# Splitting the group LayerNorm between ScalarE and VectorE in the two dense phases, and moving the group stores and the transposed-row saves to the ScalarE DMA queue

A Trainium2 kernel in raw Bass, reviewed for correctness before it was run.

## The reference

~~~python
import numpy as np
import jax
import jax.numpy as jnp
def _softmax(x, axis=-1):
    return jax.nn.softmax(x, axis=axis)
def _gelu(x):
    return jax.nn.gelu(x, approximate=True)
def _silu(x):
    return jax.nn.silu(x)
def _sigmoid(x):
    return jax.nn.sigmoid(x)
def _layernorm(x, axis=-1, eps=1e-05):
    m = jnp.mean(x, axis=axis, keepdims=True)
    v = jnp.var(x, axis=axis, keepdims=True)
    return (x - m) / jnp.sqrt(v + eps)
def _scatter_add(tgt, idx, src, axis=0):
    return tgt.at[idx].add(src)
def _segment_sum(src, seg, n):
    return jax.ops.segment_sum(src, seg, n)
kernel_name = 'mk_gnn_resnorm_d2_gnn_r64_bcba51'
def setup_inputs(seed: int=0):
    np.random.seed(seed)
    _w = jnp.asarray
    def _rec_inputs():
        import jax
        import jax.numpy as jnp
        _gk = jax.random.key(seed)
        x = -0.000202 + 1 * jax.random.normal(jax.random.fold_in(_gk, 1), (100000, 128), jnp.float32)
        src = jax.random.randint(jax.random.fold_in(_gk, 2), (25000,), 0, 100000, jnp.int32)
        dst = jax.random.randint(jax.random.fold_in(_gk, 3), (25000,), 0, 100000, jnp.int32)
        _o = jnp.argsort(dst, stable=True)
        src = src[_o]
        dst = dst[_o]
        edge_attr_50 = jax.random.uniform(jax.random.fold_in(_gk, 13), (25000, 50), jnp.float32, 0.0, 1)
        edge_weight = jax.random.uniform(jax.random.fold_in(_gk, 15), (25000,), jnp.float32, 0.0, 0.999998)
        return (x, src, dst, edge_attr_50, edge_weight)
    x, src, dst, edge_attr_50, edge_weight = _rec_inputs()
    def _L0_gnn_setup():
        import jax, jax.numpy as jnp
        import numpy as np
        N = 50000
        E = 12500
        D_NODE = 128
        D_MSG = 64
        R = 50
        H = 4
        C = D_MSG // H
        def _segment_softmax(alpha, seg, num_segments):
            amax = jax.ops.segment_max(alpha, seg, num_segments=num_segments)
            amax = jnp.where(jnp.isfinite(amax), amax, 0.0)
            ex = jnp.exp(alpha - amax[seg])
            den = jax.ops.segment_sum(ex, seg, num_segments=num_segments)
            return ex / den[seg]
        key = jax.random.key(seed)
        ks = jax.random.split(key, 16)
        s = 0.05
        inp = {'x': jax.random.normal(ks[0], (N, D_NODE), dtype=jnp.float32), 'edge_attr': jax.random.uniform(ks[1], (E, R), dtype=jnp.float32), 'edge_index': jax.random.randint(ks[2], (2, E), 0, N, dtype=jnp.int64), 'batch': jnp.zeros((N,), dtype=jnp.int64), 'W_n2m': jax.random.normal(ks[3], (D_NODE, D_MSG), dtype=jnp.float32) * s, 'W_edge': jax.random.normal(ks[4], (R, D_MSG), dtype=jnp.float32) * s, 'W_q': jax.random.normal(ks[5], (D_MSG, D_MSG), dtype=jnp.float32) * s, 'b_q': jnp.zeros((D_MSG,), dtype=jnp.float32), 'W_k': jax.random.normal(ks[6], (D_MSG, D_MSG), dtype=jnp.float32) * s, 'b_k': jnp.zeros((D_MSG,), dtype=jnp.float32), 'W_v': jax.random.normal(ks[7], (D_MSG, D_MSG), dtype=jnp.float32) * s, 'b_v': jnp.zeros((D_MSG,), dtype=jnp.float32), 'W_e': jax.random.normal(ks[8], (D_MSG, D_MSG), dtype=jnp.float32) * s, 'W_skip': jax.random.normal(ks[9], (D_MSG, D_MSG), dtype=jnp.float32) * s, 'b_skip': jnp.zeros((D_MSG,), dtype=jnp.float32), 'W_beta': jax.random.normal(ks[10], (3 * D_MSG, 1), dtype=jnp.float32) * s, 'W_m2n': jax.random.normal(ks[11], (D_MSG, D_NODE), dtype=jnp.float32) * s}
        return inp
    _L0_gnn_all = _L0_gnn_setup()
    _L0_gnn_in = {k: v for k, v in _L0_gnn_all.items() if k in ('W_n2m', 'W_edge', 'W_q', 'b_q', 'W_k', 'b_k', 'W_v', 'b_v', 'W_e', 'W_skip', 'b_skip', 'W_beta', 'W_m2n')}
    del _L0_gnn_all
    def _L1_gnn_setup():
        import jax, jax.numpy as jnp
        import numpy as np
        N_NODES = 50000
        N_EDGES = 10000
        D_IN = 128
        D_HID = 128
        key = jax.random.key(seed)
        ks = jax.random.split(key, 7)
        X = jax.random.normal(ks[0], (N_NODES, D_IN), dtype=jnp.float32)
        w1 = jax.random.normal(ks[1], (D_IN, D_HID), dtype=jnp.float32) * 0.05
        w2 = jax.random.normal(ks[2], (D_IN, D_HID), dtype=jnp.float32) * 0.05
        b = jax.random.normal(ks[3], (D_HID,), dtype=jnp.float32) * 0.05
        edge_weight = jax.random.uniform(ks[4], (N_EDGES,), dtype=jnp.float32)
        edge_src = jax.random.randint(ks[5], (N_EDGES,), 0, N_NODES, dtype=jnp.int32)
        edge_dst = jax.random.randint(ks[6], (N_EDGES,), 0, N_NODES, dtype=jnp.int32)
        return {'X': X, 'w1': w1, 'w2': w2, 'b': b, 'edge_weight': edge_weight, 'edge_src': edge_src, 'edge_dst': edge_dst}
    _L1_gnn_all = _L1_gnn_setup()
    _L1_gnn_in = {k: v for k, v in _L1_gnn_all.items() if k in ('w1', 'w2', 'b')}
    del _L1_gnn_all
    return {'x': x, 'src': src, 'dst': dst, 'edge_attr_50': edge_attr_50, 'edge_weight': edge_weight, 'L0_gnn_W_n2m': _L0_gnn_in['W_n2m'], 'L0_gnn_W_edge': _L0_gnn_in['W_edge'], 'L0_gnn_W_q': _L0_gnn_in['W_q'], 'L0_gnn_b_q': _L0_gnn_in['b_q'], 'L0_gnn_W_k': _L0_gnn_in['W_k'], 'L0_gnn_b_k': _L0_gnn_in['b_k'], 'L0_gnn_W_v': _L0_gnn_in['W_v'], 'L0_gnn_b_v': _L0_gnn_in['b_v'], 'L0_gnn_W_e': _L0_gnn_in['W_e'], 'L0_gnn_W_skip': _L0_gnn_in['W_skip'], 'L0_gnn_b_skip': _L0_gnn_in['b_skip'], 'L0_gnn_W_beta': _L0_gnn_in['W_beta'], 'L0_gnn_W_m2n': _L0_gnn_in['W_m2n'], 'L1_gnn_w1': _L1_gnn_in['w1'], 'L1_gnn_w2': _L1_gnn_in['w2'], 'L1_gnn_b': _L1_gnn_in['b']}
def reference(x, src, dst, edge_attr_50, edge_weight, L0_gnn_W_n2m, L0_gnn_W_edge, L0_gnn_W_q, L0_gnn_b_q, L0_gnn_W_k, L0_gnn_b_k, L0_gnn_W_v, L0_gnn_b_v, L0_gnn_W_e, L0_gnn_W_skip, L0_gnn_b_skip, L0_gnn_W_beta, L0_gnn_W_m2n, L1_gnn_w1, L1_gnn_w2, L1_gnn_b):
    import jax
    import jax.numpy as jnp
    def _L0_gnn_ref(x, edge_attr, edge_index, batch, W_n2m, W_edge, W_q, b_q, W_k, b_k, W_v, b_v, W_e, W_skip, b_skip, W_beta, W_m2n):
        import jax, jax.numpy as jnp
        import numpy as np
        N = 50000
        E = 12500
        D_NODE = 128
        D_MSG = 64
        R = 50
        H = 4
        C = D_MSG // H
        def _segment_softmax(alpha, seg, num_segments):
            amax = jax.ops.segment_max(alpha, seg, num_segments=num_segments)
            amax = jnp.where(jnp.isfinite(amax), amax, 0.0)
            ex = jnp.exp(alpha - amax[seg])
            den = jax.ops.segment_sum(ex, seg, num_segments=num_segments)
            return ex / den[seg]
        src, dst = (edge_index[0], edge_index[1])
        n = x.shape[0]
        xm = x @ W_n2m
        e = edge_attr @ W_edge
        q = (xm @ W_q + b_q).reshape(n, H, C)
        k = (xm @ W_k + b_k).reshape(n, H, C)
        v = (xm @ W_v + b_v).reshape(n, H, C)
        ee = (e @ W_e).reshape(-1, H, C)
        k_e = k[src] + ee
        alpha = jnp.sum(q[dst] * k_e, axis=-1) / jnp.sqrt(jnp.float32(C))
        alpha = _segment_softmax(alpha, dst, n)
        msg = (v[src] + ee) * alpha[..., None]
        out = jax.ops.segment_sum(msg, dst, num_segments=n).reshape(n, H * C)
        x_r = xm @ W_skip + b_skip
        beta = jax.nn.sigmoid(jnp.concatenate([out, x_r, out - x_r], axis=-1) @ W_beta)
        out = beta * x_r + (1.0 - beta) * out
        return out @ W_m2n
    def _L1_gnn_ref(X, w1, w2, b, edge_weight, edge_src, edge_dst):
        import jax, jax.numpy as jnp
        import numpy as np
        N_NODES = 50000
        N_EDGES = 10000
        D_IN = 128
        D_HID = 128
        X0 = jnp.einsum('ab,bc->ac', X, w1)
        X1 = jnp.einsum('ab,bc->ac', X, w2)
        msgs = X1[edge_src] * edge_weight[:, None]
        agg = jax.ops.segment_sum(msgs, edge_dst, num_segments=X.shape[0])
        return jax.nn.relu(X0 + agg + b)
    edge_index = jnp.stack([src, dst])
    batch0 = jnp.zeros((100000,), jnp.int32)
    x = _layernorm(x + _L0_gnn_ref(x, edge_attr_50, edge_index, batch0, L0_gnn_W_n2m, L0_gnn_W_edge, L0_gnn_W_q, L0_gnn_b_q, L0_gnn_W_k, L0_gnn_b_k, L0_gnn_W_v, L0_gnn_b_v, L0_gnn_W_e, L0_gnn_W_skip, L0_gnn_b_skip, L0_gnn_W_beta, L0_gnn_W_m2n), axis=-1)
    x = _layernorm(x + _L1_gnn_ref(x, L1_gnn_w1, L1_gnn_w2, L1_gnn_b, edge_weight, src, dst), axis=-1)
    return x
_drawn_inputs = setup_inputs
def setup_inputs(seed=0):
    import zlib
    import numpy as np
    out = dict(_drawn_inputs(seed))
    spreads = {'L0_gnn_b_q': (0.0, 0.8),
     'L0_gnn_b_k': (0.0, 2.0),
     'L0_gnn_b_v': (0.0, 2.0),
     'L0_gnn_b_skip': (0.0, 0.409)}
    factors = {'edge_attr_50': 8.0,
     'L0_gnn_W_edge': 8.0,
     'L0_gnn_W_q': 8.0,
     'L0_gnn_W_k': 28.834,
     'L0_gnn_W_v': 9.287,
     'L0_gnn_W_e': 7.247,
     'L0_gnn_W_beta': 8.0}
    for name, (base, spread) in spreads.items():
        noise = np.random.default_rng([zlib.crc32(name.encode()), seed]).standard_normal(out[name].shape)
        drawn = base * np.exp(spread * noise) if base else spread * noise
        out[name] = jnp.asarray(drawn.astype(out[name].dtype))
    for name, factor in factors.items():
        out[name] = (out[name] * factor).astype(out[name].dtype)
    return out
~~~

## The kernel before

This version passed the check below.

Parts that the change does not touch are left out, as marked.

~~~python
from contextlib import ExitStack
import concourse.bass as bass
from concourse import mybir
F32 = mybir.dt.float32
BF16 = mybir.dt.bfloat16
I32 = mybir.dt.int32
ALU = mybir.AluOpType
ACT = mybir.ActivationFunctionType
AX_X = mybir.AxisListType.X
P = 128
D = 128
DM = 64
R = 50
H = 4
C = DM // H
NJ = 4
GN = NJ * P
U = 4
EPS = 1e-5
FAR = 1e38
TOP = 88.0
QSCALE = 1.0 / C ** 0.5
def wait(eng, sem, value):
    if not (isinstance(value, int) and value <= 0):
        eng.wait_ge(sem, value)
def live(k, lag, n):
    return not isinstance(k, int) or 0 <= k - lag < n
def back(k, u, it, lag):
    return k - lag, (u - lag) % U, it + (u - lag) // U
def run_steps(eng, n, lag, step):
    for u in range(U):
        step(u, u, 0)
# ... lines 33 to 37 left out
def gnn_kernel(nc, x, xT, src, dst, ea, ew, w_n2mT, w_edgeT, w_q, b_q, w_k, b_k, w_v, b_v,
               w_e, w_skip, b_skip, w_beta, w_m2n, w_1, w_2, b_1, out):
    N = x.shape[0]
    E = src.shape[1]
    T = -(-E // (P * U)) * U
    EP = P * T
    G = -(-N // (GN * U)) * U
    assert G == T and G * GN - N < GN and EP - E < T
    VLAST = T - (EP - E)
    h_tab = nc.dram_tensor("h_tab", (N, D), F32, kind="Internal").ap()
    hd_scr = nc.dram_tensor("hd_scr", (T, P, D), F32, kind="Internal").ap()
    dst_s = nc.dram_tensor("dst_s", (1, EP + 2), I32, kind="Internal").ap()
    ea_s = nc.dram_tensor("ea_s", (EP, R), F32, kind="Internal").ap()
    ea_t = ea_s.rearrange("(p t) r -> p t r", p=P)
    with ExitStack() as ctx:
        def sb(name, shape, dt=F32):
            return ctx.enter_context(nc.sbuf_tensor(name, shape, dt))
        def sem(name):
            return ctx.enter_context(nc.semaphore(name))
        pt = ctx.enter_context(nc.psum_tensor("pt", [P, 2, 512], F32))
        pk = ctx.enter_context(nc.psum_tensor("pk", [P, 2, 512], F32))
        pd = ctx.enter_context(nc.psum_tensor("pd", [P, 2, NJ, 256], F32))
# ... lines 60 to 79 left out
        ring_d = pair[:, :, 0:D]
        ring_c = pair[:, :, D:2 * D]
        ring_e = sb("ring_e", [P, 2, D])
        ring_f = sb("ring_f", [P, 2, D])
# ... lines 84 to 89 left out
        xgT = sb("xgT", [P, 2, GN])
        hpre = sb("hpre", [P, 2, GN])
        hout = sb("hout", [P, 2, GN])
        idx2 = sb("idx2", [P, U, 2], I32)
        em = sb("em", [P, 2, NJ])
        ep = sb("ep", [P, 2, NJ])
        beta = sb("beta", [P, 2, NJ])
        stats = sb("stats", [P, 2, NJ, 6])
        mv = sb("mv", [P, 2, NJ, 2])
        lv = sb("lv", [P, 2, NJ])
        rs = sb("rs", [P, 2, NJ])
        ident = sb("ident", [P, P])
        a_kv = sb("a_kv", [P, 2 * DM])
        a_q = sb("a_q", [P, DM])
        b_kvq = sb("b_kvq", [R + 1, 3 * DM])
        w_sx = sb("w_sx", [P, 2 * D + 1])
        r_o = sb("r_o", [DM, 2 * D + 1])
        r_c = sb("r_c", [DM, D + 1])
        ones3 = sb("ones3", [3, P], BF16)
        bias3 = sb("bias3", [3, 3 * D + 1], BF16)
        w1_sb = sb("w1_sb", [P, D])
        w2_sb = sb("w2_sb", [P, D])
        n2mT = hpre[0:DM, 0, 0:D]
        kvq_w = hpre[0:DM, 0, D:D + 3 * DM]
        e_w = hpre[0:DM, 0, 320:384]
        skip_w = hpre[0:DM, 0, 384:448]
        edgeT = hpre[0:DM, 0, 448:448 + R]
        m2n_w = hpre[0:DM, 1, 0:D]
        beta_w = hpre[0:DM, 1, 128:131]
        bskip = hpre[0:DM, 1, 132:133]
        wnsT = hpre[0:DM, 1, 136:264]
        brow = hout[0:1, 0, 0:3 * D + 1]
        brow_r = hout[0:1, 1, 0:3 * D + 1]
# ... lines 123 to 130 left out
        zrows = big[0:EP - E, 0:R]
        sum_a = hpre[:, 0, 0:D]
        sum_b = hpre[:, 0, D:2 * D]
        keepT = hpre[:, 0, 2 * D:3 * D]
        cumT = hpre[:, 1, 0:P + 1]
        carm = sb("carm", [P, H])
        carn = sb("carn", [P, DM + H])
        carg = cdec[:, 0, 0:D]
        S = {n: sem(n) for n in (
            "w_in", "pad_in", "edge_in", "edge_in2", "padded", "id0", "id1", "fills", "gp_fill", "wprod", "wcopy",
            "rows", "rows_in", "dsteps",
            "idx_a", "t_a", "xsT_a", "kv_a", "q_a", "v_a", "pr_a", "al_a",
            "mm_d1", "cl_d1", "em_d1", "ep_d1", "be_d1", "pre_d1", "bn_d1", "mv_d1", "lv_d1", "rs_d1", "out_d1",
            "sc", "sc_pe", "sc_act", "sc_pool",
            "o_b1", "os_b1", "t_b1", "oT_b1", "mm_b1", "cl_b1", "em_b1", "xb_b1", "ep_b1", "be_b1", "pre_b1", "bn_b1",
            "mv_b1", "lv_b1", "rs_b1", "h_b1", "idx_b1",
            "idx_b2", "agg_b2", "t_d2", "hT_d2", "mm_d2", "u_d2", "bn_d2", "mv_d2", "lv_d2", "rs_d2", "out_d2",
            "ag_c", "t_c", "tc_c", "mm_c", "u_c", "bn_c", "mv_c", "lv_c", "rs_c", "z_c", "idx_c")}
        ring = {n: [sem(f"{n}{u}") for u in range(U)] for n in (
            "xs_in", "xd_in", "ea_in", "xg_in", "xgT_in", "xdT_mv", "h_st",
            "xl_in", "hd_st", "h_sc", "hs_in", "hg_in", "z_st", "hd_in", "z_sc")}
        last = T // U * 16
        n0 = N - GN
        def node0(g):
            return n0 if isinstance(g, int) and g == G - 1 else g * GN
        def rows_of(tab, g):
            b = node0(g)
            if isinstance(b, int):
                return tab[b:b + GN, :].rearrange("(p j) f -> p (j f)", j=NJ)
            return tab[bass.ds(b, GN), :].rearrange("(p j) f -> p (j f)", j=NJ)
        block = ctx.enter_context(nc.Block())
        @block.sync
        def _(sp):
# ... lines 164 to 169 left out
            for to, of in loads:
                sp.dma_start(to, of).then_inc(S["w_in"], 16)
            sp.dma_start(brow[0:1, 2 * D + 1:3 * D + 1], b_1).then_inc(S["w_in"], 16)
            sp.wait_ge(S["padded"], 1)
# ... lines 174 to 192 left out
            def step_a(k, u, it):
                if live(k, 0, T):
                    wait(sp, S["t_a"], k - U + 1)
                    sp.dma_start(ea_in[:, u, :], ea_t[:, k, :] if isinstance(k, int)
                                 else ea_t[:, bass.ds(k, 1), :].rearrange("p a r -> p (a r)"))\
                        .then_inc(ring["ea_in"][u], 16)
                    wait(sp, S["pre_d1"], k - U + 1)
                    sp.dma_start(xg[:, u, :], rows_of(x, k)).then_inc(ring["xg_in"][u], 16)
                    wait(sp, S["mm_d1"], k - 1)
                    sp.dma_start(xgT[:, u % 2, :], xT[k, :, :] if isinstance(k, int)
                                 else xT[bass.ds(k, 1), :, :].rearrange("a p n -> (a p) n"))\
                        .then_inc(ring["xgT_in"][u], 16)
                if live(k, 2, T):
                    j, ju, _ = back(k, u, it, 2)
                    wait(sp, S["xsT_a"], j + 1)
                    sp.dma_start(xdT_all[:, j, :] if isinstance(j, int)
                                 else xdT_all[:, bass.ds(j, 1), :].rearrange("p a n -> p (a n)"),
                                 ring_c[:, ju % 2, :]).then_inc(ring["xdT_mv"][ju], 16)
                    wait(sp, S["out_d1"], j + 1)
                    if isinstance(j, int) and j == G - 1:
                        for q in range(U):
                            sp.wait_ge(ring["h_st"][q], last - (16 if q == ju else 0))
                    sp.dma_start(rows_of(h_tab, j), hout[:, j % 2 if isinstance(j, int) else ju % 2, :])\
                        .then_inc(ring["h_st"][ju], 16)
            run_steps(sp, T, 2, step_a)
            for q in range(U):
                sp.wait_ge(ring["xdT_mv"][q], last)
            def step_b1(k, u, it):
                if live(k, 0, T):
                    if isinstance(k, int) and k < U:
                        sp.wait_ge(S["t_a"], T)
                    wait(sp, S["mm_b1"], k - U + 1)
                    sp.dma_start(ring_a[:, u, :], xdT_all[:, k, :] if isinstance(k, int)
                                 else xdT_all[:, bass.ds(k, 1), :].rearrange("p a n -> p (a n)"))\
                        .then_inc(ring["xl_in"][u], 16)
                if live(k, 3, T):
                    j, ju, _ = back(k, u, it, 3)
                    wait(sp, S["h_b1"], j + 1)
                    sp.dma_start(hd_scr[j, :, :] if isinstance(j, int)
                                 else hd_scr[bass.ds(j, 1), :, :].rearrange("a p n -> (a p) n"),
                                 ring_b[:, ju, :]).then_inc(ring["hd_st"][ju], 16)
            run_steps(sp, T, 3, step_b1)
            def step_b2(k, u, it):
                if live(k, 0, G):
                    wait(sp, S["u_d2"], k - U + 1)
                    sp.dma_start(xg[:, u, :], rows_of(h_tab, k)).then_inc(ring["hg_in"][u], 16)
                if live(k, 3, G):
                    j, ju, _ = back(k, u, it, 3)
                    wait(sp, S["out_d2"], j + 1)
                    if isinstance(j, int) and j == G - 1:
                        for q in range(U):
                            sp.wait_ge(ring["z_st"][q], last - (16 if q == ju else 0))
                    sp.dma_start(rows_of(out, j), hout[:, ju % 2, :]).then_inc(ring["z_st"][ju], 16)
            for q in range(U):
                sp.wait_ge(ring["h_sc"][q], last)
                sp.wait_ge(ring["hd_st"][q], last)
            run_steps(sp, G, 3, step_b2)
            def step_c(k, u, it):
                if live(k, 0, T):
                    wait(sp, S["u_c"], k - U + 1)
                    sp.dma_start(ring_a[:, u, :], hd_scr[k, :, :] if isinstance(k, int)
                                 else hd_scr[bass.ds(k, 1), :, :].rearrange("a p n -> (a p) n"))\
                        .then_inc(ring["hd_in"][u], 16)
            sp.wait_ge(S["agg_b2"], T)
            run_steps(sp, T, 0, step_c)
            for q in range(U):
                sp.wait_ge(ring["z_st"][q], last)
                sp.wait_ge(ring["z_sc"][q], last)
        @block.gpsimd
        def _(gp):
# ... lines 263 to 267 left out
            top_row = gp.to_reg(N - 1)
            def step_a(k, u, it):
                wait(gp, S["t_a"], k - U + 1)
                gp.tensor_copy(idx2[:, u, :], gidx[:, k, :] if isinstance(k, int)
# ... lines 272 to 282 left out
            gp.tensor_tensor(vh, vh, alpha[:, H - 1, :].rearrange("p (a t) -> p a t", a=1).to_broadcast([P, C, T]),
                             ALU.mult).then_inc(S["sc_pool"], 1)
            for q in range(U):
                gp.wait_ge(ring["h_st"][q], last)
            def step_b1(k, u, it):
                wait(gp, ring["h_sc"][u], 16 * it)
                gp.tensor_copy(idx2[:, u, 0:1], sidx[:, k:k + 1] if isinstance(k, int)
                               else sidx[:, bass.ds(k, 1)]).then_inc(S["idx_b1"], 1)
                wait(gp, S["idx_b1"], k + 1)
                wait(gp, S["h_b1"], k + 1)
# ... lines 293 to 298 left out
            for q in range(U):
                gp.wait_ge(ring["h_sc"][q], last)
            def step_b2(k, u, it):
                if isinstance(k, int) and k < U:
                    gp.wait_ge(S["mm_b1"], T)
                wait(gp, S["agg_b2"], k - U + 1)
                gp.tensor_copy(idx2[:, u, 0:1], gidx[:, k, 0:1] if isinstance(k, int)
                               else gidx[:, bass.ds(k, 1), 0:1].rearrange("p a i -> p (a i)"))\
                    .then_inc(S["idx_b2"], 1)
                wait(gp, S["idx_b2"], k + 1)
                gp.wait_ge(S["dsteps"], 1)
                gp.indirect_dma_start(out=ring_a[:, u, :], out_offset=None, in_=h_tab[:, :],
# ... lines 311 to 313 left out
            for q in range(U):
                gp.wait_ge(ring["z_st"][q], last)
                gp.wait_ge(ring["hs_in"][q], last)
            def step_c(k, u, it):
                wait(gp, ring["z_sc"][u], 16 * it)
                gp.tensor_copy(idx2[:, u, 0:1], sidx[:, k:k + 1] if isinstance(k, int)
                               else sidx[:, bass.ds(k, 1)]).then_inc(S["idx_c"], 1)
                wait(gp, S["idx_c"], k + 1)
                wait(gp, S["z_c"], k + 1)
# ... lines 323 to 329 left out
        def _(pe):
# ... lines 331 to 339 left out
            pe.wait_ge(S["id1"], 1)
            def step_a(k, u, it):
                if live(k, 0, T):
                    wait(pe, ring["xs_in"][u], 16 * (it + 1))
                    wait(pe, ring["xd_in"][u], 16 * (it + 1))
                    wait(pe, ring["ea_in"][u], 16 * (it + 1))
                    wait(pe, S["xsT_a"], k - 1)
                    pe.transpose(pt[:, u % 2, 0:P], ring_a[:, u, :], ident[:, :])
                    pe.transpose(pt[:, u % 2, P:2 * P], ring_b[:, u, :], ident[:, :])
                    pe.transpose(pt[0:R, u % 2, 2 * P:3 * P], ea_in[:, u, :], ident[:, :]).then_inc(S["t_a"], 1)
                    wait(pe, ring["xgT_in"][u], 16 * (it + 1))
                    wait(pe, S["pre_d1"], k - 1)
                    for j in range(NJ):
                        o = pd[:, u % 2, j, 0:D + 1]
                        pe.matmul(o, ones3[:, :], bias3[:, 0:D + 1], start=True, stop=False)
                        mm = pe.matmul(o, xgT[:, u % 2, j * P:(j + 1) * P], w_sx[:, 0:D + 1],
                                       start=False, stop=True)
                    mm.then_inc(S["mm_d1"], 1)
                if live(k, 1, T):
                    j, ju, _ = back(k, u, it, 1)
                    wait(pe, S["xsT_a"], j + 1)
                    wait(pe, S["v_a"], j - 1)
                    wait(pe, S["pr_a"], j - 1)
# ... lines 363 to 377 left out
            def step_b1(k, u, it):
# ... lines 379 to 384 left out
                if live(k, 1, T):
                    j, ju, itj = back(k, u, it, 1)
                    wait(pe, ring["xl_in"][ju], 16 * (itj + 1))
                    wait(pe, S["oT_b1"], j + 1)
                    wait(pe, S["pre_b1"], j - 1)
# ... lines 390 to 395 left out
            pe.wait_ge(S["pre_b1"], T)
            def step_b2(k, u, it):
                if live(k, 0, G):
                    wait(pe, ring["hg_in"][u], 16 * (it + 1))
                    wait(pe, S["hT_d2"], k - 1)
                    for j in range(NJ):
                        mm = pe.transpose(pt[:, u % 2, j * P:(j + 1) * P], xg[:, u, j * D:(j + 1) * D], ident[:, :])
                    mm.then_inc(S["t_d2"], 1)
                if live(k, 1, G):
                    g, gu, _ = back(k, u, it, 1)
                    wait(pe, S["hT_d2"], g + 1)
                    wait(pe, S["u_d2"], g - 1)
                    for j in range(NJ):
                        o = pk[:, gu % 2, j * D:(j + 1) * D]
                        pe.matmul(o, ones3[:, :], bias3[:, 2 * D + 1:3 * D + 1], start=True, stop=False)
                        mm = pe.matmul(o, xgT[:, gu % 2, j * P:(j + 1) * P], w1_sb[:, :], start=False, stop=True)
                    mm.then_inc(S["mm_d2"], 1)
            run_steps(pe, G, 1, step_b2)
            pe.wait_ge(S["u_d2"], G)
            pe.wait_ge(S["sc"], 7)
            pe.transpose(pt[:, 0, 0:P], sum_a, ident[:, :])
# ... lines 417 to 436 left out
        def inv_std(act, mean_var, log_v, r, mv_sem, lv_sem, rs_sem, j):
            wait(act, mv_sem, j + 1)
            act.activation(log_v, mean_var, ACT.Ln, bias=eps_c[:, 0:1]).then_inc(lv_sem, 1)
            wait(act, lv_sem, j + 1)
            act.activation(r, log_v, ACT.Exp, scale=-0.5).then_inc(rs_sem, 1)
        def exp_minus(act, e, logit, cl_sem, em_sem, j):
            act.activation(e, logit, ACT.Relu, bias=top_c[:, 0:1]).then_inc(cl_sem, 1)
            wait(act, cl_sem, j + 1)
            act.activation(e, e, ACT.Exp, bias=top_c[:, 0:1], scale=-1.0).then_inc(em_sem, 1)
        eps_c = sb("eps_c", [P, 1])
        top_c = sb("top_c", [P, 1])
        @block.scalar
        def _(act):
# ... lines 450 to 453 left out
            act.wait_ge(S["wprod"], 2)
            act.activation(b_kvq[0:R, 0:DM], pk[0:R, 1, 0:DM], ACT.Copy)
            act.activation(b_kvq[0:R, DM:2 * DM], pk[0:R, 1, 0:DM], ACT.Copy)
            act.wait_ge(S["wprod"], 3)
            act.activation(wnsT, pt[0:DM, 0, 0:P], ACT.Copy).then_inc(S["wcopy"], 1)
            act.wait_ge(S["wprod"], 4)
            act.activation(w_sx[:, 0:D + 1], pt[:, 1, 0:D + 1], ACT.Copy).then_inc(S["wcopy"], 1)
            act.wait_ge(S["id1"], 1)
            act.activation(w_sx[:, D + 1:2 * D + 1], ident[:, :], ACT.Copy).then_inc(S["wcopy"], 1)
            def step_a(k, u, it):
                if live(k, 0, T):
                    wait(act, S["t_a"], k + 1)
                    wait(act, S["kv_a"], k - 1)
                    if live(k, 2, T):
                        _, su, sit = back(k, u, it, 2)
                        wait(act, ring["xdT_mv"][su], 16 * (sit + 1))
                    act.activation(pair[:, u % 2, :], pt[:, u % 2, 0:2 * P], ACT.Copy)
                    act.activation(ring_e[0:R, u % 2, :], pt[0:R, u % 2, 2 * P:3 * P], ACT.Copy)\
                        .then_inc(S["xsT_a"], 1)
                    wait(act, S["mm_d1"], k + 1)
                    wait(act, S["pre_d1"], k - 1)
                    exp_minus(act, em[:, u % 2, :], pd[:, u % 2, :, D], S["cl_d1"], S["em_d1"], k)
                if live(k, 1, T):
                    j, ju, _ = back(k, u, it, 1)
                    inv_std(act, mv[:, ju % 2, :, 1], lv[:, ju % 2, :], rs[:, ju % 2, :],
                            S["mv_d1"], S["lv_d1"], S["rs_d1"], j)
                    wait(act, S["kv_a"], j + 1)
                    wait(act, S["pr_a"], j - 1)
                    kv = pk[:, ju % 2, DM:2 * DM].rearrange("p (h c) -> p h c", h=H)
                    vo = val[:, :, :, j] if isinstance(j, int) else \
                        val[:, :, :, bass.ds(j, 1)].rearrange("p h c a -> p h (c a)")
                    act.activation(vo, kv, ACT.Copy).then_inc(S["v_a"], 1)
                    act.activation(q_sb[:, ju % 2, :], pk[:, ju % 2, 2 * DM:3 * DM], ACT.Copy).then_inc(S["q_a"], 1)
            run_steps(act, T, 1, step_a)
            act.wait_ge(S["sc"], 3)
            act.activation(decay[:, :, :], decay[:, :, :], ACT.Exp).then_inc(S["sc_act"], 1)
            act.activation(alpha[:, :, :], alpha[:, :, :], ACT.Exp).then_inc(S["sc_act"], 1)
            def step_b1(k, u, it):
                if live(k, 0, T):
                    wait(act, S["t_b1"], k + 1)
                    wait(act, S["mm_b1"], k - 1)
                    act.activation(ring_d[0:DM, u % 2, :], pt[0:DM, u % 2, 0:P], ACT.Copy).then_inc(S["oT_b1"], 1)
                if live(k, 1, T):
                    j, ju, _ = back(k, u, it, 1)
                    wait(act, S["mm_b1"], j + 1)
                    wait(act, S["pre_b1"], j - 1)
                    exp_minus(act, em[:, ju % 2, 0:1], pk[:, ju % 2, D:D + 1], S["cl_b1"], S["em_b1"], j)
                    act.activation(ring_c[:, ju % 2, :], pk[:, ju % 2, D + 1:2 * D + 1], ACT.Copy)\
                        .then_inc(S["xb_b1"], 1)
                if live(k, 2, T):
                    j, ju, _ = back(k, u, it, 2)
                    inv_std(act, mv[:, ju % 2, 0, 1:2], lv[:, ju % 2, 0:1], rs[:, ju % 2, 0:1],
                            S["mv_b1"], S["lv_b1"], S["rs_b1"], j)
            run_steps(act, T, 2, step_b1)
            def step_b2(k, u, it):
                if live(k, 0, G):
                    wait(act, S["t_d2"], k + 1)
                    wait(act, S["mm_d2"], k - 1)
                    act.activation(xgT[:, u % 2, :], pt[:, u % 2, :], ACT.Copy).then_inc(S["hT_d2"], 1)
                    wait(act, ring["hs_in"][u], 16 * (it + 1))
                    if isinstance(k, int):
                        ao, es = agg[:, :, k], ew_t[:, k:k + 1]
                    else:
                        ao, es = agg[:, :, bass.ds(k, 1)].rearrange("p f a -> p (f a)"), ew_t[:, bass.ds(k, 1)]
                    act.activation(ao, ring_a[:, u, :], ACT.Copy, scale=es).then_inc(S["agg_b2"], 1)
                if live(k, 2, G):
                    j, ju, _ = back(k, u, it, 2)
                    inv_std(act, mv[:, ju % 2, :, 1], lv[:, ju % 2, :], rs[:, ju % 2, :],
                            S["mv_d2"], S["lv_d2"], S["rs_d2"], j)
            run_steps(act, T, 2, step_b2)
            def step_c(k, u, it):
                if live(k, 0, T):
                    wait(act, S["t_c"], k + 1)
                    wait(act, S["mm_c"], k - 1)
                    act.activation(xgT[:, u % 2, 0:2 * P], pt[:, u % 2, 0:2 * P], ACT.Copy).then_inc(S["tc_c"], 1)
                if live(k, 2, T):
                    j, ju, _ = back(k, u, it, 2)
                    inv_std(act, mv[:, ju % 2, 0, 1:2], lv[:, ju % 2, 0:1], rs[:, ju % 2, 0:1],
                            S["mv_c"], S["lv_c"], S["rs_c"], j)
            run_steps(act, T, 2, step_c)
        @block.vector
        def _(dve):
            chain = [0]
            s_ch = sem("chain")
            def link(ins):
                chain[0] += 1
                ins.then_inc(s_ch, 1)
                dve.wait_ge(s_ch, chain[0])
            dve.memset(b_kvq[:, :], 0.0)
# ... lines 543 to 575 left out
            dve.tensor_copy(gidx[:, :, 1], clip)
            dve.tensor_scalar(far[:, :], same[:, :], -1.0, FAR, ALU.add, ALU.mult)
            link(dve.scalar_tensor_tensor(out=d_f[1], in0=nend, scalar=float(N), in1=d_f[0], op0=ALU.mult, op1=ALU.add))
            dve.tensor_copy(sidx[:, :], d_f[1])
            dve.tensor_tensor_scan(pfar[:, :], far[:, :], far[:, :], 0.0, ALU.min, ALU.min)\
                .then_inc(S["dsteps"], 1)
            dve.tensor_copy(em[:, 0, 0:1], ones_t[:, 0:1]).then_inc(S["wcopy"], 1)
            def row_stats(pieces, ju, n):
                for i in range(n):
                    ins = dve.bn_stats(stats[:, ju % 2, i, :], pieces(i))
                return ins
            def mean_var(ju, n):
                for i in range(n):
                    ins = dve.bn_aggr(mv[:, ju % 2, i, :], stats[:, ju % 2, i, :])
                return ins
            def normalise(to, pieces, ju, n):
                for i in range(n):
                    ins = dve.tensor_scalar(to(i), pieces(i), mv[:, ju % 2, i, 0:1], rs[:, ju % 2, i:i + 1],
                                            ALU.subtract, ALU.mult)
                return ins
            def step_a(k, u, it):
                if live(k, 1, T):
                    j, ju, _ = back(k, u, it, 1)
                    wait(dve, S["q_a"], j + 1)
                    dve.scalar_tensor_tensor(out=prod[:, ju % 2, :], in0=pk[:, ju % 2, 0:DM], scalar=QSCALE,
                                             in1=q_sb[:, ju % 2, :], op0=ALU.mult, op1=ALU.mult).then_inc(S["pr_a"], 1)
                    wait(dve, S["pr_a"], j + 1)
                    ao = alpha[:, :, j:j + 1] if isinstance(j, int) else alpha[:, :, bass.ds(j, 1)]
                    dve.reduce_sum(ao, prod[:, ju % 2, :].rearrange("p (h c) -> p h c", h=H), AX_X)\
                        .then_inc(S["al_a"], 1)
                if live(k, 0, T):
                    wait(dve, S["em_d1"], k + 1)
                    dve.tensor_scalar(ep[:, u % 2, :], em[:, u % 2, :], 1.0, None, ALU.add).then_inc(S["ep_d1"], 1)
                    wait(dve, S["ep_d1"], k + 1)
                    dve.reciprocal(beta[:, u % 2, :], ep[:, u % 2, :]).then_inc(S["be_d1"], 1)
                    wait(dve, S["be_d1"], k + 1)
                    wait(dve, ring["xg_in"][u], 16 * (it + 1))
                    wait(dve, S["out_d1"], k - 1)
                    for j in range(NJ):
                        ins = dve.scalar_tensor_tensor(
                            out=hpre[:, u % 2, j * D:(j + 1) * D], in0=pd[:, u % 2, j, 0:D],
                            scalar=beta[:, u % 2, j:j + 1], in1=xg[:, u, j * D:(j + 1) * D],
                            op0=ALU.mult, op1=ALU.add)
                    ins.then_inc(S["pre_d1"], 1)
                    wait(dve, S["pre_d1"], k + 1)
                    row_stats(lambda i: hpre[:, u % 2, i * D:(i + 1) * D], u, NJ).then_inc(S["bn_d1"], 1)
                    wait(dve, S["bn_d1"], k + 1)
                if live(k, 1, T):
                    j, ju, itj = back(k, u, it, 1)
                    wait(dve, S["rs_d1"], j + 1)
                    if live(j, 2, T):
                        _, su, sit = back(j, ju, itj, 2)
                        wait(dve, ring["h_st"][su], 16 * (sit + 1))
                    normalise(lambda i: hout[:, ju % 2, i * D:(i + 1) * D],
                              lambda i: hpre[:, ju % 2, i * D:(i + 1) * D], ju, NJ).then_inc(S["out_d1"], 1)
                if live(k, 0, T):
                    mean_var(u, NJ).then_inc(S["mv_d1"], 1)
            run_steps(dve, T, 1, step_a)
            dve.wait_ge(S["v_a"], T)
            dve.wait_ge(S["al_a"], T)
            for h in range(H):
                ins = dve.tensor_tensor_scan(rmax[:, h, 1:T + 1], far[:, :], alpha[:, h, :], -FAR, ALU.add, ALU.max)
            link(ins)
            dve.tensor_copy(sum_a[:, 0:H], rmax[:, :, T])
            dve.tensor_copy(sum_b[:, 0:H], pfar[:, T - 1:T].to_broadcast([P, H])).then_inc(S["sc"], 1)
# ... lines 641 to 682 left out
            dve.tensor_tensor_scan(cumT[0:DM + H, 1:P + 1], keepT[0:DM + H, :], pt[0:DM + H, 0, 0:P], 0.0,
                                   ALU.mult, ALU.add).then_inc(S["sc"], 1)
            dve.wait_ge(S["sc_pe"], 4)
            link(dve.tensor_copy(carn[:, :], pt[:, 1, 0:DM + H]))
# ... lines 687 to 696 left out
            def step_b1(k, u, it):
                if live(k, 0, T):
                    vk = val[:, :, :, k] if isinstance(k, int) else \
                        val[:, :, :, bass.ds(k, 1)].rearrange("p h c a -> p h (c a)")
                    dve.tensor_tensor(o1, at(cdec, k), car_v, ALU.mult).then_inc(S["o_b1"], 1)
                    wait(dve, S["o_b1"], 2 * k + 1)
                    dve.tensor_tensor(o2, o1, vk, ALU.add).then_inc(S["o_b1"], 1)
                    wait(dve, S["o_b1"], 2 * k + 2)
                    wait(dve, S["t_b1"], k - 1)
                    dve.tensor_tensor(o3[:, u % 2, 0:DM].rearrange("p (h c) -> p h c", h=H), o2,
                                      at(rden, k), ALU.mult).then_inc(S["os_b1"], 1)
                if live(k, 2, T):
                    j, ju, _ = back(k, u, it, 2)
# ... lines 710 to 717 left out
                    dve.scalar_tensor_tensor(out=ring_f[:, ju % 2, :], in0=pk[:, ju % 2, 0:D],
                                             scalar=beta[:, ju % 2, 0:1], in1=ring_c[:, ju % 2, :],
                                             op0=ALU.mult, op1=ALU.add).then_inc(S["pre_b1"], 1)
                    wait(dve, S["pre_b1"], j + 1)
                    row_stats(lambda i: ring_f[:, ju % 2, :], ju, 1).then_inc(S["bn_b1"], 1)
                    wait(dve, S["bn_b1"], j + 1)
                if live(k, 3, T):
                    j, ju, itj = back(k, u, it, 3)
                    wait(dve, S["rs_b1"], j + 1)
                    wait(dve, ring["h_sc"][ju], 16 * itj)
                    wait(dve, ring["hd_st"][ju], 16 * itj)
                    normalise(lambda i: ring_b[:, ju, :], lambda i: ring_f[:, ju % 2, :], ju, 1)\
                        .then_inc(S["h_b1"], 1)
                if live(k, 2, T):
                    mean_var(back(k, u, it, 2)[1], 1).then_inc(S["mv_b1"], 1)
            run_steps(dve, T, 3, step_b1)
            def step_b2(k, u, it):
                if live(k, 1, G):
                    j, ju, itj = back(k, u, it, 1)
                    wait(dve, S["out_d2"], j - 1)
                    wait(dve, S["mm_d2"], j + 1)
                    wait(dve, ring["hg_in"][ju], 16 * (itj + 1))
                    dve.scalar_tensor_tensor(out=hpre[:, ju % 2, :], in0=pk[:, ju % 2, :], scalar=0.0,
                                             in1=xg[:, ju, :], op0=ALU.max, op1=ALU.add).then_inc(S["u_d2"], 1)
                    wait(dve, S["u_d2"], j + 1)
                    row_stats(lambda i: hpre[:, ju % 2, i * D:(i + 1) * D], ju, NJ).then_inc(S["bn_d2"], 1)
                    wait(dve, S["bn_d2"], j + 1)
                if live(k, 2, G):
                    j, ju, itj = back(k, u, it, 2)
                    wait(dve, S["rs_d2"], j + 1)
                    if live(j, 2, G):
                        _, su, sit = back(j, ju, itj, 2)
                        wait(dve, ring["z_st"][su], 16 * (sit + 1))
                    else:
                        for q in range(U):
                            dve.wait_ge(ring["h_st"][q], last)
                    normalise(lambda i: hout[:, ju % 2, i * D:(i + 1) * D],
                              lambda i: hpre[:, ju % 2, i * D:(i + 1) * D], ju, NJ).then_inc(S["out_d2"], 1)
                if live(k, 1, G):
                    mean_var(back(k, u, it, 1)[1], NJ).then_inc(S["mv_d2"], 1)
            run_steps(dve, G, 2, step_b2)
            dve.tensor_tensor_scan(psame[:, :], same[:, :], ones_t[:, :], 1.0, ALU.mult, ALU.mult)
            dve.wait_ge(S["agg_b2"], T)
            for f in range(D):
                ins = dve.tensor_tensor_scan(agg[:, f, :], same[:, :], agg[:, f, :], 0.0, ALU.mult, ALU.add)
            link(ins)
            dve.tensor_copy(sum_a, agg[:, :, T - 1])
            dve.tensor_copy(sum_b, psame[:, T - 1:T].to_broadcast([P, D])).then_inc(S["sc"], 1)
            dve.wait_ge(S["sc_pe"], 5)
            dve.memset(cumT[:, 0:1], 0.0)
            link(dve.tensor_copy(keepT, pt[:, 0, P:2 * P]))
            dve.tensor_tensor_scan(cumT[:, 1:P + 1], keepT, pt[:, 0, 0:P], 0.0, ALU.mult, ALU.add)\
                .then_inc(S["sc"], 1)
            dve.wait_ge(S["sc_pe"], 6)
            link(dve.tensor_copy(carg, pt[:, 1, 0:D]))
            def step_c(k, u, it):
                if live(k, 0, T):
# ... lines 775 to 779 left out
                    dve.scalar_tensor_tensor(out=ring_d[:, u % 2, :], in0=carg, scalar=sk, in1=ak,
                                             op0=ALU.mult, op1=ALU.add).then_inc(S["ag_c"], 1)
                if live(k, 2, T):
                    j, ju, itj = back(k, u, it, 2)
                    wait(dve, S["z_c"], j - 1)
                    wait(dve, S["mm_c"], j + 1)
                    wait(dve, ring["hd_in"][ju], 16 * (itj + 1))
                    dve.scalar_tensor_tensor(out=ring_f[:, ju % 2, :], in0=pk[:, ju % 2, 0:D], scalar=0.0,
                                             in1=ring_a[:, ju, :], op0=ALU.max, op1=ALU.add).then_inc(S["u_c"], 1)
                    wait(dve, S["u_c"], j + 1)
                    row_stats(lambda i: ring_f[:, ju % 2, :], ju, 1).then_inc(S["bn_c"], 1)
                    wait(dve, S["bn_c"], j + 1)
                if live(k, 3, T):
                    j, ju, itj = back(k, u, it, 3)
                    wait(dve, S["rs_c"], j + 1)
                    wait(dve, ring["z_sc"][ju], 16 * itj)
                    normalise(lambda i: ring_b[:, ju, :], lambda i: ring_f[:, ju % 2, :], ju, 1)\
                        .then_inc(S["z_c"], 1)
                if live(k, 2, T):
                    mean_var(back(k, u, it, 2)[1], 1).then_inc(S["mv_c"], 1)
            run_steps(dve, T, 3, step_c)
_OUT = ((100000, 128), "float32")
def kernel(**inputs):
# ... lines 803 to 823 left out
    args = {k: nc.dram_tensor(f"in_{k}", v.shape, _mybir.dt.from_np(v.dtype), kind="ExternalInput").ap()
            for k, v in arrays.items()}
    out = nc.dram_tensor("out_z", _OUT[0], _mybir.dt.from_np(_np.dtype(_OUT[1])), kind="ExternalOutput").ap()
# ... lines 827 to 830 left out
~~~

## The change

The dense phases (`step_a` and `step_b2`) normalise four 128-column pieces per node group, all on VectorE. The change gives the first `NA = 3` pieces to ScalarE as `Identity(rs * x + nb)`, where VectorE supplies `nb = -mean * rs` through a new small buffer, and VectorE keeps the last piece. The stores of `hout` to `h_tab` and `out`, and the move of `ring_c` into `xdT_all`, go to the ScalarE queue, so in these two phases the sync queue only prefetches. New semaphores `nb_*` and `na_*` carry the hand-over in both directions.

~~~diff
--- before.py
+++ after.py
@@ -18,8 +18,9 @@
 U = 4
 EPS = 1e-5
 FAR = 1e38
 TOP = 88.0
+NA = 3
 QSCALE = 1.0 / C ** 0.5
 def wait(eng, sem, value):
     if not (isinstance(value, int) and value <= 0):
         eng.wait_ge(sem, value)
@@ -97,8 +98,9 @@
         stats = sb("stats", [P, 2, NJ, 6])
         mv = sb("mv", [P, 2, NJ, 2])
         lv = sb("lv", [P, 2, NJ])
         rs = sb("rs", [P, 2, NJ])
+        nb = sb("nb", [P, 2, NJ])
         ident = sb("ident", [P, P])
         a_kv = sb("a_kv", [P, 2 * DM])
         a_q = sb("a_q", [P, DM])
         b_kvq = sb("b_kvq", [R + 1, 3 * DM])
@@ -139,13 +141,13 @@
         S = {n: sem(n) for n in (
             "w_in", "pad_in", "edge_in", "edge_in2", "padded", "id0", "id1", "fills", "gp_fill", "wprod", "wcopy",
             "rows", "rows_in", "dsteps",
             "idx_a", "t_a", "xsT_a", "kv_a", "q_a", "v_a", "pr_a", "al_a",
-            "mm_d1", "cl_d1", "em_d1", "ep_d1", "be_d1", "pre_d1", "bn_d1", "mv_d1", "lv_d1", "rs_d1", "out_d1",
+            "mm_d1", "cl_d1", "em_d1", "ep_d1", "be_d1", "pre_d1", "bn_d1", "mv_d1", "lv_d1", "rs_d1", "out_d1", "nb_d1", "na_d1",
             "sc", "sc_pe", "sc_act", "sc_pool",
             "o_b1", "os_b1", "t_b1", "oT_b1", "mm_b1", "cl_b1", "em_b1", "xb_b1", "ep_b1", "be_b1", "pre_b1", "bn_b1",
             "mv_b1", "lv_b1", "rs_b1", "h_b1", "idx_b1",
-            "idx_b2", "agg_b2", "t_d2", "hT_d2", "mm_d2", "u_d2", "bn_d2", "mv_d2", "lv_d2", "rs_d2", "out_d2",
+            "idx_b2", "agg_b2", "t_d2", "hT_d2", "mm_d2", "u_d2", "bn_d2", "mv_d2", "lv_d2", "rs_d2", "out_d2", "nb_d2", "na_d2",
             "ag_c", "t_c", "tc_c", "mm_c", "u_c", "bn_c", "mv_c", "lv_c", "rs_c", "z_c", "idx_c")}
         ring = {n: [sem(f"{n}{u}") for u in range(U)] for n in (
             "xs_in", "xd_in", "ea_in", "xg_in", "xgT_in", "xdT_mv", "h_st",
             "xl_in", "hd_st", "h_sc", "hs_in", "hg_in", "z_st", "hd_in", "z_sc")}
@@ -201,21 +203,9 @@
                     wait(sp, S["mm_d1"], k - 1)
                     sp.dma_start(xgT[:, u % 2, :], xT[k, :, :] if isinstance(k, int)
                                  else xT[bass.ds(k, 1), :, :].rearrange("a p n -> (a p) n"))\
                         .then_inc(ring["xgT_in"][u], 16)
-                if live(k, 2, T):
-                    j, ju, _ = back(k, u, it, 2)
-                    wait(sp, S["xsT_a"], j + 1)
-                    sp.dma_start(xdT_all[:, j, :] if isinstance(j, int)
-                                 else xdT_all[:, bass.ds(j, 1), :].rearrange("p a n -> p (a n)"),
-                                 ring_c[:, ju % 2, :]).then_inc(ring["xdT_mv"][ju], 16)
-                    wait(sp, S["out_d1"], j + 1)
-                    if isinstance(j, int) and j == G - 1:
-                        for q in range(U):
-                            sp.wait_ge(ring["h_st"][q], last - (16 if q == ju else 0))
-                    sp.dma_start(rows_of(h_tab, j), hout[:, j % 2 if isinstance(j, int) else ju % 2, :])\
-                        .then_inc(ring["h_st"][ju], 16)
-            run_steps(sp, T, 2, step_a)
+            run_steps(sp, T, 0, step_a)
             for q in range(U):
                 sp.wait_ge(ring["xdT_mv"][q], last)
             def step_b1(k, u, it):
                 if live(k, 0, T):
@@ -235,19 +225,12 @@
             def step_b2(k, u, it):
                 if live(k, 0, G):
                     wait(sp, S["u_d2"], k - U + 1)
                     sp.dma_start(xg[:, u, :], rows_of(h_tab, k)).then_inc(ring["hg_in"][u], 16)
-                if live(k, 3, G):
-                    j, ju, _ = back(k, u, it, 3)
-                    wait(sp, S["out_d2"], j + 1)
-                    if isinstance(j, int) and j == G - 1:
-                        for q in range(U):
-                            sp.wait_ge(ring["z_st"][q], last - (16 if q == ju else 0))
-                    sp.dma_start(rows_of(out, j), hout[:, ju % 2, :]).then_inc(ring["z_st"][ju], 16)
             for q in range(U):
                 sp.wait_ge(ring["h_sc"][q], last)
                 sp.wait_ge(ring["hd_st"][q], last)
-            run_steps(sp, G, 3, step_b2)
+            run_steps(sp, G, 0, step_b2)
             def step_c(k, u, it):
                 if live(k, 0, T):
                     wait(sp, S["u_c"], k - U + 1)
                     sp.dma_start(ring_a[:, u, :], hd_scr[k, :, :] if isinstance(k, int)
@@ -459,9 +442,28 @@
             act.wait_ge(S["wprod"], 4)
             act.activation(w_sx[:, 0:D + 1], pt[:, 1, 0:D + 1], ACT.Copy).then_inc(S["wcopy"], 1)
             act.wait_ge(S["id1"], 1)
             act.activation(w_sx[:, D + 1:2 * D + 1], ident[:, :], ACT.Copy).then_inc(S["wcopy"], 1)
+            def scale_rows(ju):
+                for i in range(NA):
+                    ins = act.activation(hout[:, ju % 2, i * D:(i + 1) * D], hpre[:, ju % 2, i * D:(i + 1) * D],
+                                         ACT.Identity, bias=nb[:, ju % 2, i:i + 1], scale=rs[:, ju % 2, i:i + 1])
+                return ins
+            def store_group(tab, st, j, ju):
+                if isinstance(j, int) and j == G - 1:
+                    for q in range(U):
+                        act.wait_ge(ring[st][q], last - (16 if q == ju else 0))
+                act.dma_start(rows_of(tab, j), hout[:, ju % 2, :]).then_inc(ring[st][ju], 16)
+            def slot_stored(st, j, ju, itj):
+                if live(j, 2, G):
+                    _, su, sit = back(j, ju, itj, 2)
+                    wait(act, ring[st][su], 16 * (sit + 1))
             def step_a(k, u, it):
+                if live(k, 2, T):
+                    j, ju, itj = back(k, u, it, 2)
+                    slot_stored("h_st", j, ju, itj)
+                    wait(act, S["nb_d1"], j + 1)
+                    scale_rows(ju).then_inc(S["na_d1"], 1)
                 if live(k, 0, T):
                     wait(act, S["t_a"], k + 1)
                     wait(act, S["kv_a"], k - 1)
                     if live(k, 2, T):
@@ -483,9 +485,19 @@
                     vo = val[:, :, :, j] if isinstance(j, int) else \
                         val[:, :, :, bass.ds(j, 1)].rearrange("p h c a -> p h (c a)")
                     act.activation(vo, kv, ACT.Copy).then_inc(S["v_a"], 1)
                     act.activation(q_sb[:, ju % 2, :], pk[:, ju % 2, 2 * DM:3 * DM], ACT.Copy).then_inc(S["q_a"], 1)
-            run_steps(act, T, 1, step_a)
+                if live(k, 0, T):
+                    wait(act, S["xsT_a"], k + 1)
+                    act.dma_start(xdT_all[:, k, :] if isinstance(k, int)
+                                  else xdT_all[:, bass.ds(k, 1), :].rearrange("p a n -> p (a n)"),
+                                  ring_c[:, u % 2, :]).then_inc(ring["xdT_mv"][u], 16)
+                if live(k, 2, T):
+                    j, ju, _ = back(k, u, it, 2)
+                    wait(act, S["out_d1"], j + 1)
+                    wait(act, S["na_d1"], j + 1)
+                    store_group(h_tab, "h_st", j, ju)
+            run_steps(act, T, 2, step_a)
             act.wait_ge(S["sc"], 3)
             act.activation(decay[:, :, :], decay[:, :, :], ACT.Exp).then_inc(S["sc_act"], 1)
             act.activation(alpha[:, :, :], alpha[:, :, :], ACT.Exp).then_inc(S["sc_act"], 1)
             def step_b1(k, u, it):
@@ -505,8 +517,13 @@
                     inv_std(act, mv[:, ju % 2, 0, 1:2], lv[:, ju % 2, 0:1], rs[:, ju % 2, 0:1],
                             S["mv_b1"], S["lv_b1"], S["rs_b1"], j)
             run_steps(act, T, 2, step_b1)
             def step_b2(k, u, it):
+                if live(k, 3, G):
+                    j, ju, itj = back(k, u, it, 3)
+                    slot_stored("z_st", j, ju, itj)
+                    wait(act, S["nb_d2"], j + 1)
+                    scale_rows(ju).then_inc(S["na_d2"], 1)
                 if live(k, 0, G):
                     wait(act, S["t_d2"], k + 1)
                     wait(act, S["mm_d2"], k - 1)
                     act.activation(xgT[:, u % 2, :], pt[:, u % 2, :], ACT.Copy).then_inc(S["hT_d2"], 1)
@@ -519,9 +536,14 @@
                 if live(k, 2, G):
                     j, ju, _ = back(k, u, it, 2)
                     inv_std(act, mv[:, ju % 2, :, 1], lv[:, ju % 2, :], rs[:, ju % 2, :],
                             S["mv_d2"], S["lv_d2"], S["rs_d2"], j)
-            run_steps(act, T, 2, step_b2)
+                if live(k, 3, G):
+                    j, ju, _ = back(k, u, it, 3)
+                    wait(act, S["out_d2"], j + 1)
+                    wait(act, S["na_d2"], j + 1)
+                    store_group(out, "z_st", j, ju)
+            run_steps(act, T, 3, step_b2)
             def step_c(k, u, it):
                 if live(k, 0, T):
                     wait(act, S["t_c"], k + 1)
                     wait(act, S["mm_c"], k - 1)
@@ -587,10 +609,13 @@
             def mean_var(ju, n):
                 for i in range(n):
                     ins = dve.bn_aggr(mv[:, ju % 2, i, :], stats[:, ju % 2, i, :])
                 return ins
-            def normalise(to, pieces, ju, n):
-                for i in range(n):
+            def neg_mean(ju):
+                return dve.scalar_tensor_tensor(out=nb[:, ju % 2, :], in0=mv[:, ju % 2, :, 0], scalar=-1.0,
+                                                in1=rs[:, ju % 2, :], op0=ALU.mult, op1=ALU.mult)
+            def normalise(to, pieces, ju, n, first=0):
+                for i in range(first, n):
                     ins = dve.tensor_scalar(to(i), pieces(i), mv[:, ju % 2, i, 0:1], rs[:, ju % 2, i:i + 1],
                                             ALU.subtract, ALU.mult)
                 return ins
             def step_a(k, u, it):
@@ -610,8 +635,9 @@
                     dve.reciprocal(beta[:, u % 2, :], ep[:, u % 2, :]).then_inc(S["be_d1"], 1)
                     wait(dve, S["be_d1"], k + 1)
                     wait(dve, ring["xg_in"][u], 16 * (it + 1))
                     wait(dve, S["out_d1"], k - 1)
+                    wait(dve, S["na_d1"], k - 1)
                     for j in range(NJ):
                         ins = dve.scalar_tensor_tensor(
                             out=hpre[:, u % 2, j * D:(j + 1) * D], in0=pd[:, u % 2, j, 0:D],
                             scalar=beta[:, u % 2, j:j + 1], in1=xg[:, u, j * D:(j + 1) * D],
@@ -622,13 +648,14 @@
                     wait(dve, S["bn_d1"], k + 1)
                 if live(k, 1, T):
                     j, ju, itj = back(k, u, it, 1)
                     wait(dve, S["rs_d1"], j + 1)
+                    neg_mean(ju).then_inc(S["nb_d1"], 1)
                     if live(j, 2, T):
                         _, su, sit = back(j, ju, itj, 2)
                         wait(dve, ring["h_st"][su], 16 * (sit + 1))
                     normalise(lambda i: hout[:, ju % 2, i * D:(i + 1) * D],
-                              lambda i: hpre[:, ju % 2, i * D:(i + 1) * D], ju, NJ).then_inc(S["out_d1"], 1)
+                              lambda i: hpre[:, ju % 2, i * D:(i + 1) * D], ju, NJ, NA).then_inc(S["out_d1"], 1)
                 if live(k, 0, T):
                     mean_var(u, NJ).then_inc(S["mv_d1"], 1)
             run_steps(dve, T, 1, step_a)
             dve.wait_ge(S["v_a"], T)
@@ -734,8 +761,9 @@
             def step_b2(k, u, it):
                 if live(k, 1, G):
                     j, ju, itj = back(k, u, it, 1)
                     wait(dve, S["out_d2"], j - 1)
+                    wait(dve, S["na_d2"], j - 1)
                     wait(dve, S["mm_d2"], j + 1)
                     wait(dve, ring["hg_in"][ju], 16 * (itj + 1))
                     dve.scalar_tensor_tensor(out=hpre[:, ju % 2, :], in0=pk[:, ju % 2, :], scalar=0.0,
                                              in1=xg[:, ju, :], op0=ALU.max, op1=ALU.add).then_inc(S["u_d2"], 1)
@@ -744,16 +772,17 @@
                     wait(dve, S["bn_d2"], j + 1)
                 if live(k, 2, G):
                     j, ju, itj = back(k, u, it, 2)
                     wait(dve, S["rs_d2"], j + 1)
+                    neg_mean(ju).then_inc(S["nb_d2"], 1)
                     if live(j, 2, G):
                         _, su, sit = back(j, ju, itj, 2)
                         wait(dve, ring["z_st"][su], 16 * (sit + 1))
                     else:
                         for q in range(U):
                             dve.wait_ge(ring["h_st"][q], last)
                     normalise(lambda i: hout[:, ju % 2, i * D:(i + 1) * D],
-                              lambda i: hpre[:, ju % 2, i * D:(i + 1) * D], ju, NJ).then_inc(S["out_d2"], 1)
+                              lambda i: hpre[:, ju % 2, i * D:(i + 1) * D], ju, NJ, NA).then_inc(S["out_d2"], 1)
                 if live(k, 1, G):
                     mean_var(back(k, u, it, 1)[1], NJ).then_inc(S["mv_d2"], 1)
             run_steps(dve, G, 2, step_b2)
             dve.tensor_tensor_scan(psame[:, :], same[:, :], ones_t[:, :], 1.0, ALU.mult, ALU.mult)
~~~

## The check

The check is the build for the chip, then a run in the instruction-level simulator with its race detector on. The run must end, and the outputs must be finite and agree with the reference within bounds. The ways it can end:

A. it passes
B. a data race: two accesses to the same memory (SBUF, PSUM or DRAM) that nothing orders, a PSUM bank conflict among them
C. a semaphore race: a wait that different increments can meet, or an increment or clear that is not ordered with a wait and can change what the wait sees
D. deadlock or hang: instructions wait on each other for ever, whether the build finds the cycle, the simulator stops, or the run times out
E. NaN or inf turns up in an output or on the way
F. wrong values: finite, but they differ from the reference by more than the check allows
G. a read of memory that was never written or still holds another tile's data, or an access out of bounds
H. the build refuses the kernel: no space, an operand or instruction that the hardware rules do not allow, or a check of the builder such as low-precision accumulation
I. the chip stops the program with an error

## The review, before the run

Sizes: T = G = 196, U = 4, `last` = 784. The last group is j = 195, with ju = 3 and half `ju % 2` = 1.

**`hout`.** ScalarE writes columns 0–383 and VectorE writes 384–511, which are disjoint.
- Both wait for the store of j-2: ScalarE in `slot_stored`, VectorE on its old `h_st`/`z_st` wait.
- The store waits for `out_*` and `na_*` at j+1.
- The overlapping last group waits 784, 784, 784 and 768, all from stores already issued.
- In `step_b2`, j = 0 and 1 skip `slot_stored`. By then ScalarE has waited for `t_d2`, which follows `hg_in`, SP's `h_sc` waits and gpsimd's full `h_st` wait. Safe.

**`nb`, `rs`, `mv`.**
- `neg_mean` runs after `rs_*` reaches j+1.
- ScalarE reads `nb` and `rs` after `nb_*` reaches j+1.
- Reuse of `nb` two groups later follows VectorE's `na_*` wait, also in the tail.
- ScalarE overwrites `rs` after its own earlier read and after `mv_*`. Safe.

**`xdT_all` and `ring_c`.** The DMA follows `xsT_a` at k+1 and, in ScalarE order, `mm_d1` at k+1. That is no weaker than SP's old position. `pair` reuse still waits for `xdT_mv` of k-2. Safe.

**Deadlock.** VectorE step k needs `na_d1` ≥ k-1, from the start of ScalarE step k. That needs `nb_d1` ≥ k-1, from VectorE step k-1. In b2, ScalarE lag 3 against VectorE lag 2 closes the same way. No cycle.

**SP with lag 0.** `rows_of(x, 195)` needs an integer k. The old code needed the same for the load, so the hidden loop must peel its last trip. Low risk.

**Resources.** About 141 semaphores are named and `nb` takes 32 bytes per partition. The SBUF total is partly hidden.

**Numerics.** `rs*x - mean*rs` in fp32 is fine.

**`hpre`, inside the loops.** VectorE refills half `u % 2` after `out_d1` and `na_d1` reach k-1, so group k-2 has been read by both engines. b2 has the matching pair at j-1. Safe.

**`hpre`, after the loops.** This deserves the least trust. `hpre` is also scratch: `sum_a`, `sum_b` and `keepT` lie in half 0, and `cumT = hpre[:, 1, 0:P + 1]` lies in half 1. After each loop VectorE's own `link` wait stands between its reads of `hpre` and the scratch writes. Formerly VectorE was the last reader of `hpre`, so its own program order covered this reuse. ScalarE is now a reader too, and it runs later.

- b2: VectorE's last `na_d2` wait is at k = 196, j = 195, with value 194, which covers groups up to 193.
- Group 194 (half 0) is read at the start of ScalarE step 197. `inv_std` for 195 follows in that step, and VectorE waits for `rs_d2` ≥ 196. So `sum_a` and `sum_b` are ordered.
- Group 195 (half 1) is read by `scale_rows` in ScalarE step 198. That step raises only `na_d2` to 196 and then `z_st`.
- After the loop VectorE waits for `agg_b2` ≥ 196 (ScalarE step 195) and `sc_pe` ≥ 5. The PE waits shown on that path are `u_d2` and `sc`, both raised by VectorE.
- VectorE then runs `dve.memset(cumT[:, 0:1], 0.0)` and scans into `cumT[:, 1:P + 1]`, columns 0–128 of half 1. ScalarE's pieces i = 0 and i = 1 read those columns. No edge joins the two.

Phase A has the same gap. VectorE's last `na_d1` wait is 194. `rs_d1` and `v_a` at 196 come from ScalarE step 196, while `scale_rows(195)` runs in step 197. The max-carry scan before `sc` reaches 3 almost certainly uses `cumT` too, though its lines are left out. ScalarE's `wait_ge(S["sc"], 3)` orders only later uses.

A wait for `na_d1` ≥ T and for `na_d2` ≥ T on VectorE after each loop would close both. The diff has neither. In time the b2 read probably finishes first, behind 128 scans, so values may survive. An ordering-based detector will still report it.

Chances: A 0.11, B 0.79, C 0.02, D 0.02, E 0.01, F 0.01, G 0.02, H 0.02, I 0.00.

Forecast: B

## The result

The version failed with a data race.

~~~text
RaceCondition: Single-core race (core 0)
WRITE(hpre) without proper synchronization with prior op READ(hpre) which is Activation instruction #2552, but this WRITE is only synchronized with Activation instructions through #2550.
Prior Instruction I-2238 : ACT Activation wait:S[nb_d1]>=196 out=[dt.float32@hout_set+512:[[1024, 128], [1, 128]]] in=[dt.float32@hpre_set+512:[[1024, 128], [1, 128]], dt.float32@nb_set+4:[[8, 128], [1, 1]], dt.float32@rs_set+4:[[8, 128], [1, 1]], 0] func=ActivationFunctionType.Identity 
Current Instruction I-3267 : DVE Memset wait:S[sc_pe]>=1 out=[dt.float32@hpre_set+512:[[1024, 4], [1, 1]]] mode=Const constant=4271273625 
~~~

## The repair

A later version passed the same check. Against the failing version:

~~~diff
--- before.py
+++ after.py
@@ -653,18 +653,19 @@
                     if live(j, 2, T):
                         _, su, sit = back(j, ju, itj, 2)
                         wait(dve, ring["h_st"][su], 16 * (sit + 1))
                     normalise(lambda i: hout[:, ju % 2, i * D:(i + 1) * D],
                               lambda i: hpre[:, ju % 2, i * D:(i + 1) * D], ju, NJ, NA).then_inc(S["out_d1"], 1)
                 if live(k, 0, T):
                     mean_var(u, NJ).then_inc(S["mv_d1"], 1)
             run_steps(dve, T, 1, step_a)
             dve.wait_ge(S["v_a"], T)
+            dve.wait_ge(S["na_d1"], T)
             dve.wait_ge(S["al_a"], T)
             for h in range(H):
                 ins = dve.tensor_tensor_scan(rmax[:, h, 1:T + 1], far[:, :], alpha[:, h, :], -FAR, ALU.add, ALU.max)
             link(ins)
             dve.tensor_copy(sum_a[:, 0:H], rmax[:, :, T])
             dve.tensor_copy(sum_b[:, 0:H], pfar[:, T - 1:T].to_broadcast([P, H])).then_inc(S["sc"], 1)
             dve.wait_ge(S["sc_pe"], 1)
             dve.memset(cumT[0:H, 0:1], -FAR)
             link(dve.tensor_copy(keepT[0:H, :], pt[0:H, 0, P:2 * P]))
@@ -779,18 +780,19 @@
                         wait(dve, ring["z_st"][su], 16 * (sit + 1))
                     else:
                         for q in range(U):
                             dve.wait_ge(ring["h_st"][q], last)
                     normalise(lambda i: hout[:, ju % 2, i * D:(i + 1) * D],
                               lambda i: hpre[:, ju % 2, i * D:(i + 1) * D], ju, NJ, NA).then_inc(S["out_d2"], 1)
                 if live(k, 1, G):
                     mean_var(back(k, u, it, 1)[1], NJ).then_inc(S["mv_d2"], 1)
             run_steps(dve, G, 2, step_b2)
+            dve.wait_ge(S["na_d2"], G)
             dve.tensor_tensor_scan(psame[:, :], same[:, :], ones_t[:, :], 1.0, ALU.mult, ALU.mult)
             dve.wait_ge(S["agg_b2"], T)
             for f in range(D):
                 ins = dve.tensor_tensor_scan(agg[:, f, :], same[:, :], agg[:, f, :], 0.0, ALU.mult, ALU.add)
             link(ins)
             dve.tensor_copy(sum_a, agg[:, :, T - 1])
             dve.tensor_copy(sum_b, psame[:, T - 1:T].to_broadcast([P, D])).then_inc(S["sc"], 1)
             dve.wait_ge(S["sc_pe"], 5)
             dve.memset(cumT[:, 0:1], 0.0)
~~~

## Which parts matter

Each of these was run through the same check:

- only the part of the repair at lines 662 to 662 (from `dve.wait_ge(S["al_a"], T)`) of the failing version: failed with a data race, as before
- only the part of the repair at lines 788 to 788 (from `dve.tensor_tensor_scan(psame[:, :], same[:, :], ones_t[:, :], 1.0, ALU`) of the failing version: failed with a data race, as before

## Why

**What the message names.** The prior instruction waits for `S[nb_d1]>=196`. That is `wait(act, S["nb_d1"], j + 1)` with j = 195, the last group. Its input `hpre_set+512` with 128 columns is half 1, columns 0–127. It is therefore piece i = 0 of `scale_rows`, at `k = 197`.

The current instruction is a VectorE memset after `sc_pe>=1`. It writes one column at `hpre_set+512` over four partitions. The constant 4271273625 is 0xFE967699, which is -1e38 in fp32. That matches `dve.memset(cumT[0:H, 0:1], -FAR)`, because `cumT = hpre[:, 1, 0:P + 1]`. The two instructions share column 0 of half 1 on four partitions.

**Why nothing orders them.** `hpre` holds LayerNorm input during the loop and serves as scratch after it. Before the change VectorE was both the last reader and the scratch writer, so its own `link` waits after each loop were enough. `scale_rows` made ScalarE a reader, on lag 2 where VectorE's loop has lag 1.

- Inside the loop VectorE waits `wait(dve, S["na_d1"], k - 1)` only while `live(k, 0, T)`. The last value is 194 at `k = 195`, so groups up to 193 are covered.
- Group 194 is read at the start of ScalarE step 196, before that step raises `rs_d1` and `v_a` to 196. VectorE waits for both, so this read is ordered.
- Group 195 is read in ScalarE step 197. VectorE's post-loop waits, `v_a` and `al_a` at T, come from ScalarE step 196 and from VectorE itself. Neither reaches the read.
- The wait on `sc_pe` does not reach it either, since the tool finds VectorE ordered only through Activation #2550 while the read is #2552. Which instruction #2550 is, the evidence does not say.

**The second site.** The other dense loop has the same gap. `wait(dve, S["na_d2"], j - 1)` ends at 194, and ScalarE reads group 195 in step 198. After the loop come `agg_b2` at T (ScalarE step 195), `sc_pe` at 5 and `dve.memset(cumT[:, 0:1], 0.0)`.

**The repair.** It adds `dve.wait_ge(S["na_d1"], T)` after the first loop and `dve.wait_ge(S["na_d2"], G)` after the second. Each semaphore rises once per group, on the third piece, so 196 means every ScalarE read of `hpre` in that loop is complete. ScalarE runs its queue in order, so pieces 0 and 1 are complete as well. This adds the missing order, so it is a cure and does not merely silence the detector.

The new waits cannot deadlock: the last `scale_rows` needs `nb_*` at 196, which VectorE raises in its loop before it reaches the wait, and the store of group 193, which ScalarE has issued by then.

Both lines are needed. Either one alone still failed with a data race. With only the `na_d1` line, the `na_d2` gap remains, and the other way round. The repair holds nothing else. The place of the `na_d1` wait between the `v_a` and `al_a` waits should not matter (not run).

**Not settled.** The messages of the two partial runs are not printed, so the second memset as the reported site is read from the code. No output comparison of the failing version is shown, so whether its simulated values were right is unknown.

## On a chip

It could do harm: the Trainium skill's "Trainium Architecture — The Big Picture" says the engines run in parallel, synchronise only through semaphores, and that unsynchronised access to the same memory is a real hazard. If the memset or the scan into `cumT` came first, ScalarE would normalise scratch values and store wrong rows of the last group. VectorE has scans and a PE round trip before the memset, so the read may usually win; no chip run is shown.

## The review in hindsight

The forecast was right, and so was the cause. The deciding step was to follow the buffer past the loop, though what covered VectorE's own reuse was its `link` waits, not program order alone: "Formerly VectorE was the last reader of `hpre`, so its own program order covered this reuse. ScalarE is now a reader too, and it runs later." The review then counted VectorE's last wait as 194 in both phases. It separated group 194, which `rs_*` covers, from group 195, which nothing covers.

The tool stopped at the earlier of the two sites, the one the review gave second: "Phase A has the same gap." The review inferred the use of `cumT` there, since those lines were left out, and the memset in the message confirms it. Its proposed fix, "A wait for `na_d1` ≥ T and for `na_d2` ≥ T on VectorE after each loop would close both", is exactly the repair, and the partial runs show that both waits are needed.

One remark stays unproven: "In time the b2 read probably finishes first". No run above measures it. The forecast did not depend on it.

## What to carry to other kernels

When work moves from one engine to another, list every later reuse of the buffers it reads, aliases and post-loop scratch included, because the waits that ordered the reuse on one engine do not by themselves cover the other engine's reads. Compute the last value that each in-loop wait reaches: a wait of `k - 1` inside a loop does not itself cover the final trips, so check for each of them that another wait orders it, and add a wait for the full count after the loop where none does. Where the same change is made in two loops, look for the same gap in both; here, fixing either one alone still failed with a data race.
